# A change to a kernel

A Trainium2 kernel in raw Bass. Each change is traced through the code before it is run; then its result is given, and at the end why.

## The inputs

The reference program's inputs, by name, type and shape:

~~~text
x: float32 [4, 512, 128]
ctx_1024: float32 [4, 77, 128]
itok_BxS_0_255: int32 [4, 512]
mask_BxSxS2_if1: int32 [4, 512, 77]
mask_BxS2_bk0: bool [4, 77]
mask_SxS2_bk1: bool [512, 77]
L0_xattn_Wq: float32 [128, 128]
L0_xattn_bq: float32 [128]
L0_xattn_Wk: float32 [128, 128]
L0_xattn_bk: float32 [128]
L0_xattn_Wv: float32 [128, 128]
L0_xattn_bv: float32 [128]
L0_ffn_ln_g: float32 [128]
L0_ffn_ln_b: float32 [128]
L0_ffn_attn_w: float32 [128, 128]
L0_ffn_attn_b: float32 [128]
L0_ffn_gate_w: float32 [128, 8]
L0_ffn_w1: float32 [8, 128, 512]
L0_ffn_b1: float32 [8, 512]
L0_ffn_w2: float32 [8, 512, 128]
L0_ffn_b2: float32 [8, 128]
L0_ffn_next_w: float32 [128, 128]
L0_ffn_next_b: float32 [128]
L1_xattn_Wqkv: float32 [128, 384]
L1_xattn_bqkv: float32 [384]
L1_xattn_Wo: float32 [128, 128]
L1_xattn_bo: float32 [128]
L1_ffn_gate_w: float32 [8, 128]
L1_ffn_gate_proj_w: float32 [8, 256, 128]
L1_ffn_up_proj_w: float32 [8, 256, 128]
L1_ffn_down_proj_w: float32 [8, 128, 256]
L2_xattn_Wq: float32 [128, 128]
L2_xattn_bq: float32 [128]
L2_xattn_Wk: float32 [128, 128]
L2_xattn_bk: float32 [128]
L2_xattn_Wv: float32 [128, 128]
L2_xattn_bv: float32 [128]
L2_xattn_Wo: float32 [128, 128]
L2_xattn_bo: float32 [128]
L2_ffn_weight_q: int8 [128, 128]
L2_ffn_weight_scale: float32 [128]
L2_ffn_bias: float32 [128]
L3_xattn_Wqkv: float32 [4, 384, 128]
L3_xattn_bqkv: float32 [4, 384]
L3_xattn_Wo: float32 [4, 128, 128]
L3_xattn_bo: float32 [4, 128]
L3_xattn_Wq_c: float32 [4, 128, 128]
L3_xattn_Wkv_c: float32 [4, 256, 128]
L3_xattn_Wo_c: float32 [4, 128, 128]
L3_xattn_Wg: float32 [4, 512, 128]
L3_xattn_Wu: float32 [4, 512, 128]
L3_xattn_Wd: float32 [4, 128, 512]
L3_xattn_n1: float32 [4, 128]
L3_xattn_n2: float32 [4, 128]
L3_xattn_n3: float32 [4, 128]
L3_xattn_nf: float32 [128]
L3_ffn_router_w: float32 [128, 8]
L3_ffn_router_b: float32 [8]
L3_ffn_expert_w: float32 [8, 128, 128]
L3_ffn_expert_b: float32 [8, 128]
~~~

## The kernel

This version passes the check below. Parts that the changes do not touch are left out, as marked.

~~~python
import numpy as np
import concourse.bass as bass
from concourse import mybir
from contextlib import ExitStack
from itertools import zip_longest
P = 128
B, S, D = 4, 512, 128
NI = S // P
NT = B * NI
SC = 77
SK = SC + SC % 2
MASK_W = (SC + 3) // 4
G, HG, HR = 4, 4, 32
# ... lines 14 to 37 left out
ROW_W = 4 * P + E8
U_WK, U_WQ, U_WV, U_WO, U_BQ, U_BV, U_BO, U_W = 0, 512, 640, 768, 896, 1024, 1152, 1280
L_QKV, L_WO, L_BQKV, L_BO, L_ATT = 0, 384, 512, 896, 1024
# ... lines 41 to 46 left out
        self.idle, self.full, self.slots, self.holds, self.earlier = {}, {}, {}, {}, {}
# ... lines 48 to 65 left out
    def slot(self, ring, tile):
        if tile not in self.slots:
            if not self.idle[ring]:
                self.idle[ring].append(self.slots[self.full[ring].pop(0)][1])
            at = self.idle[ring].pop(0)
            self.earlier[tile] = self.holds.get((ring, at))
            self.holds[ring, at] = tile
            self.slots[tile] = ring, at
            self.full[ring].append(tile)
        return self.slots[tile][1]
    def freed(self, ring, tile):
        self.slot(ring, tile)
        return ("free", self.earlier[tile]) if self.earlier[tile] else None
class Marks:
    def __init__(self, table, engine):
        self.table, self.engine = table, engine
        self.known, self.latest = {}, None
    def made(self, name, *events):
        name = f"{self.engine}_{name}"
        self.latest = (name, self.table.step(name, 1, events))
        return self.table.sem(name), 1
    def landed(self, name, *events):
        self.table.step(name, 16, events)
        return self.table.sem(name), 16
    def own(self):
        return {self.latest[0]: self.latest[1]} if self.latest else {}
    def need(self, *events):
        out = {}
        for ev in events:
            if ev is None:
                continue
            for name, n in (ev if isinstance(ev, dict) else self.table.value.get(ev, {})).items():
                if self.known.get(name, 0) < n:
                    out[name] = max(n, out.get(name, 0))
        self.known.update(out)
        return [(self.table.sem(name), n) for name, n in out.items()]
class Rehearsal:
    def then_inc(self, *a):
        return self
# ... lines 105 to 121 left out
def beside(*phases):
    return [sum((part or [] for part in row), []) for row in zip_longest(*phases)]
UNITS = [
# ... lines 125 to 134 left out
def cross_steps(n):
    u = UNITS[n]
    def prepare(b):
        s = [[("stats", "u", n, b)]] if u["first"] else []
        s += [([("apply", "u", n, b)] if u["first"] else []) + [("kv_project", n, b)], [("kv_cut", n, b)],
              [("kv_spread", n, b, 0)], [("kv_spread", n, b, 2)] + ([("turn", "u", n, b)] if u["first"] else []),
              [("q_project", n, b)], [("q_cut", n, b)]]
        return s
    def scores(b):
        s = [[("q_turn", n, b, 0)]]
        for g in range(G):
            for half in range(2):
                s.append([("max", n, b, g, half)] + ([("q_full", n, b, g - 1)] if half and g else [])
                         + ([("q_turn", n, b, 1)] if g == 0 and half else []))
        return s
    def attend(b):
        tiles = [[("logits", n, b, k // 2, k % 2)] for k in range(2 * G)]
        tiles[2].insert(0, ("q_full", n, b, G - 1))
        tiles[3] += [("values", n, b, 0)]
        tiles[5] += [("values", n, b, 1)]
        tiles[6] += [("o_out", "u", n, b, 0)]
        tiles[7] += [("values", n, b, 2), ("o_turn", "u", n, b, 0)]
        return tiles + [[("o_norm", "u", n, b, 0)], [("values", n, b, 3)]]
    def finish(b):
        s = [[("o_out", "u", n, b, 1)], [("o_turn", "u", n, b, 1)], [("o_norm", "u", n, b, 1)], []]
        if u["proj"]:
# ... lines 161 to 167 stand in the diff
    for row, step in placed:
        rows[row].append(step)
    return rows
def self_steps(l):
# ... lines 172 to 204 stand in the diff
    first = [[[[("stats", "f0", 0, b)], [("apply", "f0", 0, b), ("stats", "f0", 1, b)], [("apply", "f0", 1, b)], [], [],
               [("turn", "f0", 0, b)], [("turn", "f0", 1, b)], [("f0_attn", b)]],
              [[("f0_hidden", b, i)] for i in range(NI)],
              [[("f0_down", b)], [], [("f0_next", b)]]] for b in range(B)]
    first[1][0] = beside(first[1][0], [[("masks1",)], [], [], [("mask_turn", "l1")]])
# ... lines 210 to 212 left out
    items = [[[[("f1_hidden", b, x, c)] for c in range(2)], [[("f1_down", b, x, i)] for i in range(2)],
              [[("f1_add", b, x)]]] for b in range(B) for x in range(E8)]
    items[0][0] = beside(items[0][0], [[("choose", k)] for k in range(3)])
    items[1][0] = beside(items[1][0], [[("admit", k)] for k in range(3)], [[("extras",)]])
    every += items + cross_steps(3)
    items = [[[[("stats", "f2", 0, b)], [("apply", "f2", 0, b), ("quantise", b)], [], [], [("turn", "f2", 0, b)]],
              [[("f2_matmul", b)]], [[("stats", "in", 0, b)], [("apply", "in", 0, b)]]] for b in range(B)]
    items[0][0] = beside(items[0][0], [[("clear",)]])
    every += items
    for l in range(NL):
        project, rotate, items = self_steps(l)
# ... lines 224 to 263 left out
def build(nc, io):
    F32, BF, I32, FR = mybir.dt.float32, mybir.dt.bfloat16, mybir.dt.int32, mybir.dt.float32r
    U8, I8 = mybir.dt.uint8, mybir.dt.int8
    ALU, ACT, AX = mybir.AluOpType, mybir.ActivationFunctionType, mybir.AxisListType
    ORDER = program_order()
    with ExitStack() as ctx:
        T = Table(nc, ctx)
        def sb(name, shape, dt=F32):
            return ctx.enter_context(nc.sbuf_tensor(name, shape, dt))
        def bufs(ring, n, make):
            T.ring(ring, n)
            return [make(i) for i in range(n)]
        A = sb("A", [P, 8192])
        w1 = A[:, 0:4096].rearrange("p (e f) -> p e f", e=E8)
        w2 = A[:, 4096:8192].rearrange("p (e c d) -> p e c d", e=E8, c=4)
        gate1 = A[:, 0:2048].rearrange("p (e h) -> p e h", e=E8)
# ... lines 280 to 288 stand in the diff
        x = sb("x", [P, NT, D])
        hT = sb("hT", [P, B, S])
        hn = bufs("hn", 2, lambda n: sb(f"hn{n}", [P, NI, D]))
# ... lines 292 to 298 stand in the diff
        bias_q_raw = sb("bias_q", [P, NT * SK // 2])
        bias_k_raw = sb("bias_k", [P, B * S // 2])
        bias_q = bias_q_raw[:, :].bitcast(BF).rearrange("p (t k) -> p t k", t=NT)
        bias_k = bias_k_raw[:, :].bitcast(BF).rearrange("p (b s) -> p b s", b=B)
        k_extra = bias_q_raw[:, 0:G * SK].rearrange("p (g k) -> p g k", g=G)
        qkv = sb("qkv", [P, NI, 3 * D])
        rope_b = sb("rope_b", [P, NI * 2 * D])
        cst = sb("cst", [P, CONST_W])
        ident_b = sb("ident_b", [P, P], BF)
        causal_b = sb("causal_b", [P, P], BF)
        cumul_b = sb("cumul_b", [P, 2 * P], BF)
        vec = sb("vec", [P, VEC_W])
        rows = sb("rows", [P, ROW_W])
# ... lines 312 to 314 left out
        ctxT = sb("ctxT", [P, B, SK])
        expert_b = sb("expert_b", [E8, D])
        wq8_words = sb("wq8", [P, D // 4], I32)
        wqb = sb("wqb", [P, D], BF)
        moments = bufs("moments", 3, lambda n: sb(f"moments{n}", [P, NI * 9]))
        rstd = bufs("rstd", 3, lambda n: sb(f"rstd{n}", [P, NI]))
        f2x = bufs("f2x", 2, lambda n: sb(f"f2x{n}", [P, 2 * NI + S // 2]))
# ... lines 322 to 328 stand in the diff
        acc = bufs("acc", 2, lambda n: ps(f"acc{n}", [P, S]))
        def const(name):
            a, w = CONST_COLS[name]
            return cst[:, a:a + w]
        ident = const("ident")
# ... lines 334 to 377 left out
        def sync(e):
            m = Marks(T, "sp")
            need, landed = m.need, m.landed
# ... lines 381 to 419 left out
            def f0_down(b):
                if b == B - 1:
                    for w in need(("f0_down", b)):
                        e.wait_ge(*w)
                    for dst, name in ((gate1, "gate1"), (up1, "up1"), (down1, "down1")):
                        e.dma_start(dst, io[name]).then_inc(*landed("load_experts1", ("experts1",)))
            def masks1():
# ... lines 427 to 429 left out
                e.dma_start(am_w, io["attn_mask"].rearrange("(i p) k -> p i k", p=P)).then_inc(*landed("load_masks1"))
                e.dma_start(pm_w, io["pad_mask"].partition_broadcast(P)).then_inc(*landed("load_masks1", ("masks1",)))
            def extras():
                for w in need(("values", 2, B - 1, G - 1)):
                    e.wait_ge(*w)
                e.dma_start(k_extra, io["k_extra"]).then_inc(*landed("load_extras", ("extras",)))
            def masks3(k):
                if k == 0:
# ... lines 438 to 440 left out
                    e.dma_start(seg_i, io["seg"]).then_inc(*landed("load_segments", ("segments",)))
            def out_project(kind, k, b):
                if kind == "s" and b == B - 1 and k + 1 < NL:
                    attention_weights(k + 1)
                elif kind == "s" and b == B - 1:
                    T.slot("att_w", ("att_w", NL))
                    for w in need(T.freed("att_w", ("att_w", NL))):
                        e.wait_ge(*w)
                    e.dma_start(att_w[:, 0:E8 * D], io["expert_w"]).then_inc(*landed("load_experts3", ("experts3",)))
# ... lines 450 to 470 stand in the diff
                yield
            for b in range(B):
# ... lines 473 to 475 left out
        def tensor(e):
            m = Marks(T, "pe")
# ... lines 478 to 484 stand in the diff
                for b in range(B):
                    tile = ("mask_turn", name, b)
                    s = wide[T.slot("wide", tile)]
                    for w in need(T.freed("wide", tile), ("mask_q", name)):
# ... lines 489 to 494 left out
                s = wide[T.slot("wide", tile)]
                ring, held = norm_of(kind, k, b)[4]
                src = hn[T.slot(ring, held)]
                for w in need(T.freed("wide", tile), ("quantised", b) if kind == "f2" else ("applied", kind, k, b)):
# ... lines 499 to 505 left out
                s = wide[T.slot("wide", tile)]
                for w in need(T.freed("wide", tile), ("unit", n)):
# ... lines 508 to 514 left out
                s = wide[T.slot("wide", tile)]
                for w in need(T.freed("wide", tile), ("turned", "u", n if UNITS[n]["first"] else n - 1, b)):
# ... lines 517 to 527 left out
            def q_turn(n, b, pair):
                tile, qt = ("q_turn", n, b, pair), cut_queries(("qt", n, b))
                s = wide[T.slot("wide", tile)]
                for w in need(T.freed("wide", tile), ("q_high", n, b), ("q_twin", n, b)):
# ... lines 532 to 541 left out
            def scores_max(n, b, g, half):
                masked, tile = UNITS[n]["masked"], ("max", n, b, g, half)
                s = wide[T.slot("wide", tile)]
                q = q_g[T.slot("q_g", ("q_g", n, b, g // 2))][:, g % 2, :]
                for w in need(T.freed("wide", tile)):
                    e.wait_ge(*w)
                for tt in range(2):
                    t = 2 * half + tt
                    bank = s[:, S * tt:S * tt + HG * SK].rearrange("p (i k) -> p i k", i=HG)
# ... lines 551 to 557 left out
                i_mm.then_inc(*made("scores", tile))
            def logits(n, b, g, hp):
                masked, tile = UNITS[n]["masked"], ("logits", n, b, g, hp)
                s = wide[T.slot("wide", tile)]
                q = q_g[T.slot("q_g", ("q_g", n, b, g // 2))][:, g % 2, :]
                for w in need(T.freed("wide", tile), ("mask_k", masked) if masked else None):
                    e.wait_ge(*w)
                for ii in range(2):
                    i = 2 * hp + ii
                    bank = s[0:SC, S * ii:S * ii + S]
                    if masked:
                        mm(bank, ident_b[0:SC, 0:SC], bias_k[0:SC, b, :], stop=False)
                    if ii == 0:
                        for w in need(("q_filled", n, b, g)):
                            e.wait_ge(*w)
                    i_mm = mm(bank, kx[:, i, g, SK * b:SK * b + SC], q[:, :], start=not masked)
                i_mm.then_inc(*made("logits", tile, *([("free", ("q_g", n, b, g // 2))] if hp and g % 2 else [])))
            def values(n, b, g):
                tile = ("o", "u", n, b, g // 2)
                a = acc[T.slot("acc", tile)]
                if g % 2 == 0:
                    for w in need(T.freed("acc", tile)):
                        e.wait_ge(*w)
                for w in need(("prob", n, b, g, 0), ("prob", n, b, g, 1)):
                    e.wait_ge(*w)
                for i in range(HG):
                    p = prob[T.slot("prob", ("prob", n, b, g, i // 2))]
                    at0 = head_at(g, i)
                    i_mm = mm(a[HR * i:HR * i + HR, :], vx[0:SC, b, at0:at0 + HR], p[0:SC, S * (i % 2):S * (i % 2) + S],
                              start=g % 2 == 0, stop=g % 2 == 1)
                i_mm.then_inc(*made("values", ("values", n, b, g), ("free", ("prob", n, b, g, 0)),
                                    ("free", ("prob", n, b, g, 1)), *([tile] if g % 2 else [])))
            def o_turn(kind, k, b, g):
                tile = ("o_turn", kind, k, b, g)
                s, src = wide[T.slot("wide", tile)], oT[T.slot("oT", ("oT", kind, k, b, g))]
                for w in need(T.freed("wide", tile), ("oT", kind, k, b, g)):
# ... lines 594 to 596 left out
                i_mm.then_inc(*made("o_turn", tile, ("free", ("oT", kind, k, b, g))))
            def out_turn(kind, k, b):
                tile = ("out_turn", kind, k, b)
                s, src = wide[T.slot("wide", tile)], o_tok[T.slot("o_tok", ("o_tok", kind, k, b))]
                for w in need(T.freed("wide", tile), ("o_norm", kind, k, b, G // 2 - 1)):
# ... lines 602 to 606 left out
                tile, held = ("out_project", kind, k, b), ("oT", kind, k, b, "out")
                s, src = wide[T.slot("wide", tile)], oT[T.slot("oT", held)]
# ... lines 609 to 612 left out
                for w in need(T.freed("wide", tile), held):
# ... lines 614 to 620 left out
                s, t = wide[T.slot("wide", tile)], prob[T.slot("prob", held)]
                for w in need(T.freed("wide", tile), ("turned", "f0", 1, b)):
# ... lines 623 to 626 left out
                s = wide[T.slot("wide", tile)]
                for w in need(T.freed("wide", tile), ("experts0",), ("f0_hT", b)):
# ... lines 629 to 634 left out
                s, h = wide[T.slot("wide", tile)], hid[T.slot("hid", held)]
                for w in need(T.freed("wide", tile), ("f0_gelu", b)):
# ... lines 637 to 645 left out
                s, y2 = wide[T.slot("wide", tile)], prob[T.slot("prob", ("f0_out", b))]
                for w in need(T.freed("wide", tile), ("f0_biased", b)):
# ... lines 648 to 653 left out
                s = wide[T.slot("wide", tile)]
                for w in need(T.freed("wide", tile), ("turned", "g1", 0, b)):
# ... lines 656 to 668 left out
                s = wide[T.slot("wide", tile)]
                for w in need(T.freed("wide", tile), ("experts1",), ("turned", "g1", 0, b)):
# ... lines 671 to 687 left out
                s = wide[T.slot("wide", tile)]
                qb = f2x[T.slot("f2x", ("f2", b))][:, 2 * NI:].bitcast(BF)
                for w in need(T.freed("wide", tile), ("turned", "f2", 0, b)):
# ... lines 691 to 696 left out
                s, wt = wide[T.slot("wide", tile)], att_w
                for w in need(T.freed("wide", tile), ("att_w", l), ("turned", "s", l, b)):
# ... lines 699 to 703 left out
            def qk_turn(l, b, g):
                tile = ("sqk_turn", l, b, g)
                s = wide[T.slot("wide", tile)]
                for w in need(T.freed("wide", tile), ("sq_cut", l, b), ("sk_cut", l, b)):
                    e.wait_ge(*w)
                turn_queries(s[:, 0:S], cut_queries(("sqt", l, b)), g)
# ... lines 710 to 725 stand in the diff
                for w in need(T.freed("acc", tile), ("smax_in", l, b, g)):
                    e.wait_ge(*w)
                turn_queries(a, cut_queries(("sqt", l, b)), g).then_inc(
                    *made("q_turn", tile, *([("free", ("sqt", l, b))] if g == G - 1 else [])))
            def self_logits(l, b, g, j, h0):
                tile = ("slogits", l, b, g, j, h0)
                s, qk = wide[T.slot("wide", tile)], q_g[T.slot("q_g", ("sq", l, b, g))]
                for w in need(T.freed("wide", tile), ("sq_filled", l, b, g)):
                    e.wait_ge(*w)
                for jj in (j,) if j < 2 else (2, 3):
                    for i in (h0, h0 + 1):
                        r, at0 = slice(HR * i, HR * i + HR), S * (i - h0) + (S // 2 if jj == 3 else 0)
                        i_mm = mm(s[:, at0:at0 + S - P * jj], qk[r, 1, P * jj:P * jj + P], qk[r, 0, P * jj:S])
                ends = [("free", ("sq", l, b, g))] if (j, h0) == (2, 2) else []
                i_mm.then_inc(*made("logits", tile, *ends))
            def self_values(l, b, g, j):
# ... lines 742 to 749 left out
                for i in range(HG):
# ... lines 751 to 755 left out
                    at1 = pitch * (i % 2) + at_key
                    p = prob[T.slot("prob", pb)][:, at1:at1 + S - P * j]
                    at0 = head_at(g, i)
# ... lines 759 to 761 left out
                    ends += [tile] + ([("free", ("vs", l, b))] if g == G - 1 else [])
# ... lines 763 to 765 left out
                s, wt = wide[T.slot("wide", tile)], ffn_w
                for w in need(T.freed("wide", tile), ("ffn_w", l), ("turned", "f3", l, b)):
# ... lines 768 to 815 left out
                        s = wide[T.slot("wide", tile)]
                        for w in need(T.freed("wide", tile) if half == 0 else None, ("experts3",)):
# ... lines 818 to 820 left out
            do = dict(mask_turn=mask_turn, turn=turn, kv_project=kv_project, q_project=q_project, q_turn=q_turn,
                      q_full=q_full, max=scores_max, logits=logits, values=values, o_turn=o_turn, out_turn=out_turn,
                      out_project=out_project, f0_attn=f0_attn, f0_hidden=f0_hidden, f0_down=f0_down, f0_next=f0_next,
# ... lines 824 to 831 left out
        def vector(e):
# ... lines 833 to 838 left out
            for i in range(HG):
                for g in range(G):
                    e.tensor_copy(kx[:, i, g, :], small[:, 0:1].broadcast_to([P, B * SK])).then_inc(*made("begin"))
            for w in need(("const",)):
                e.wait_ge(*w)
            e.tensor_copy(ident_b[:, :], ident).then_inc(*made("begin"))
            e.tensor_copy(causal_b[:, :], const("causal")).then_inc(*made("begin"))
            e.tensor_copy(cumul_b[:, 0:P], const("cumul")).then_inc(*made("begin"))
            e.memset(cumul_b[:, P:2 * P], 1.0).then_inc(*made("begin"))
            for w in need(("small",)):
                e.wait_ge(*w)
            e.tensor_copy(wqb[:, :], wq8_words[:, :].bitcast(I8)).then_inc(*made("begin"))
# ... lines 851 to 857 stand in the diff
            yield
            def stats(kind, k, b):
# ... lines 860 to 937 left out
            def kv_spread(n, b, i0):
# ... lines 939 to 941 left out
                for i in (i0, i0 + 1):
                    r = slice(HR * i, HR * i + HR)
                    e.scalar_tensor_tensor(out=kx[r, i, :, SK * b:SK * b + SK], in0=high[r],
                                           scalar=const("pick")[r, 1:2], in1=whole[r], op0=ALU.mult,
                                           op1=ALU.add).then_inc(*made("kv", *([("kv", n, b)] if i == HG - 1 else [])))
            def q_project(n, b):
# ... lines 948 to 951 left out
                e.tensor_tensor(qkv[:, :, 0:D], by_tile(s[:, 0:S]),
                                wt[:, U_BQ:U_BQ + D].unsqueeze(1).broadcast_to([P, NI, D]), ALU.add).then_inc(
                    *made("q", ("free", ("q_project", n, b)), *ends))
            def q_cut(n, b):
                dh = UNITS[n]["dh"]
                qt = cut_queries(("qt", n, b))
                src = qkv[:, :, 0:D].rearrange("p t (h r) -> p t h r", r=dh)[:, :, 0:16, :]
                for w in need(own(), T.freed("hid", ("qt", n, b))):
                    e.wait_ge(*w)
                high = qt[:, :, :, 0:dh]
                high_part(high, src).then_inc(*made("q", ("q_top", n, b)))
                for w in need(own()):
                    e.wait_ge(*w)
# ... lines 965 to 971 stand in the diff
                for w in need(own()):
                    e.wait_ge(*w)
                return e.tensor_tensor(v[:, :, :, MROW + 1], top, v[:, :, :, MROW], ALU.subtract)
            def scores_max(n, b, g, half):
                tile = ("max", n, b, g, half)
                s = wide[T.slot("wide", tile)]
# ... lines 978 to 981 left out
                e.tensor_reduce(maxima[g % 2][:, 2 * half:2 * half + 2, :], v, AX.X, ALU.max, negate=True).then_inc(
                    *made("max", ("free", tile)))
                if half == 1:
                    fill_maxima(cut_queries(("qt", n, b)), g).then_inc(*made("max_in", ("max_in", n, b, g)))
            def o_norm(kind, k, b, g):
                dh = UNITS[k]["dh"] if kind == "u" else 8
                tile, held = ("o_turn", kind, k, b, g), ("o_tok", kind, k, b)
                s, ot = wide[T.slot("wide", tile)], o_tok[T.slot("o_tok", held)]
# ... lines 990 to 999 left out
            def out_project(kind, k, b):
# ... lines 1001 to 1210 left out
                    e.tensor_copy(seg, seg_i).then_inc(*made("mask"))
                    for w in need(own()):
                        e.wait_ge(*w)
                    e.tensor_scalar(seg_lo, seg, -float(LOOKBACK), None, ALU.add).then_inc(*made("mask"))
# ... lines 1215 to 1224 left out
                    e.tensor_tensor(late, late, bq, ALU.max).then_inc(*made("mask"))
# ... lines 1226 to 1230 left out
            def qkv_project(l, b, half):
# ... lines 1232 to 1234 left out
                bias = wt[:, L_BQKV:L_BQKV + 3 * D].unsqueeze(1).broadcast_to([P, 2, 3 * D])
# ... lines 1236 to 1247 left out
            def cut_q(l, b):
                qt, src = cut_queries(("sqt", l, b)), rot[:, :, 0:16, :]
                for w in need(own(), T.freed("hid", ("sqt", l, b)), ("rotated", l, b)):
                    e.wait_ge(*w)
                high_part(qt[:, :, :, 0:PART], src).then_inc(*made("cut", ("sq_top", l, b)))
                for w in need(own()):
                    e.wait_ge(*w)
                e.tensor_tensor(qt[:, :, :, 2 * PART:3 * PART], src, qt[:, :, :, 0:PART], ALU.subtract).then_inc(
                    *made("cut", ("sq_cut", l, b)))
            def cut_k(l, b):
# ... lines 1258 to 1262 left out
                for w in need(own()):
                    e.wait_ge(*w)
                e.tensor_tensor(k_tok[:, :, :, PART:2 * PART], src, k_tok[:, :, :, 0:PART], ALU.subtract).then_inc(
# ... lines 1266 to 1285 stand in the diff
                for w in need(("f3_silu", l, b, c)):
                    e.wait_ge(*w)
                e.tensor_tensor(h[:, c, :], s[:, S:2 * S], h[:, c, :], ALU.mult).then_inc(
                    *made("f3_mul", ("f3_mul", l, b, c), ("free", ("f3_hidden", l, b, c))))
            def f3_add(l, b):
# ... lines 1291 to 1295 left out
            def m_route(b):
# ... lines 1297 to 1299 left out
                e.tensor_tensor(lg, acc[T.slot("acc", ("m_route", b))][:, 0:NI * E8].rearrange("p (i e) -> p i e", e=E8),
                                rows[:, R_RB:R_RB + E8].unsqueeze(1).broadcast_to([P, NI, E8]), ALU.add).then_inc(
# ... lines 1302 to 1333 left out
            do = dict(stats=stats, apply=apply, kv_project=kv_project, kv_cut=kv_cut, kv_spread=kv_spread,
# ... lines 1335 to 1338 left out
                      causal_max=causal_max, f3_hidden=f3_hidden, f3_add=f3_add, m_route=m_route, m_softmax=m_softmax,
# ... lines 1340 to 1342 left out
                    do[kind](*at)
                yield
# ... lines 1345 to 1355 stand in the diff
            def copy(out, src):
                return e.activation(out, src, ACT.Copy, bias=0.0, scale=1.0)
# ... lines 1358 to 1361 left out
                    s = wide[T.slot("wide", tile)]
                    for w in need(tile, ("values", after, B - 1, G - 1) if after is not None else None):
# ... lines 1364 to 1366 left out
            def turn(kind, k, b):
                tile, ends = ("turn", kind, k, b), []
                s = wide[T.slot("wide", tile)][:, 0:S]
                if kind == "f0":
                    held = ("f0_in", b)
                    t = prob[T.slot("prob", held)]
                    for w in need(tile, T.freed("prob", held) if k == 0 else None):
# ... lines 1374 to 1376 left out
                    else:
                        i_op = e.activation(t[:, S:2 * S], s, ACT.Identity, bias=vec[:, V_LNB:V_LNB + 1],
                                            scale=vec[:, V_LNG:V_LNG + 1])
# ... lines 1380 to 1383 left out
                else:
                    at0 = V_N1 + k if kind == "s" else V_N3 + k if kind == "f3" else V_N2 + k - 4 if k >= 4 else None
# ... lines 1386 to 1392 left out
                s = wide[T.slot("wide", tile)]
# ... lines 1394 to 1403 left out
            def logits(n, b, g, hp):
                tile, pb = ("logits", n, b, g, hp), ("prob", n, b, g, hp)
                s, p = wide[T.slot("wide", tile)], prob[T.slot("prob", pb)]
                for w in need(tile, T.freed("prob", pb)):
                    e.wait_ge(*w)
                e.activation(p[0:SC, :], s[0:SC, :], ACT.Exp, bias=0.0, scale=1.0).then_inc(
                    *made("exp", pb, ("free", tile)))
            def o_out(kind, k, b, g):
# ... lines 1412 to 1415 left out
            def out_turn(kind, k, b):
# ... lines 1417 to 1449 left out
            def qk_turn(l, b, g):
                tile, held = ("sqk_turn", l, b, g), ("sq", l, b, g)
                s = wide[T.slot("wide", tile)]
                for w in need(tile, T.freed("q_g", held)):
                    e.wait_ge(*w)
                copy(q_g[T.slot("q_g", held)][:, :, :].rearrange("p g s -> p (g s)"), s[:, :]).then_inc(
                    *made("q", ("sqk_copied", l, b, g), ("free", tile)))
# ... lines 1457 to 1462 left out
            def self_logits(l, b, g, j, h0):
                tile, pb = ("slogits", l, b, g, j, h0), ("sprob", l, b, g, j, h0)
                s, p = wide[T.slot("wide", tile)], prob[T.slot("prob", pb)]
                n, pitch = self_tile(j)
# ... lines 1467 to 1478 left out
            def m_softmax(b):
# ... lines 1480 to 1482 left out
                e.activation(pv, pv, ACT.Exp, bias=0.0, scale=1.0).then_inc(*made("exp", ("m_exp", b)))
# ... lines 1484 to 1488 left out
            do = dict(mask_turn=mask_turn, turn=turn, q_turn=q_turn, q_full=q_full, logits=logits, o_out=o_out,
                      out_turn=out_turn, f0_hidden=f0_hidden, f0_next=f0_next, choose=choose, f1_hidden=f1_hidden,
                      qk_turn=qk_turn, self_full=self_full, self_logits=self_logits, f3_hidden=f3_hidden,
# ... lines 1492 to 1496 left out
        def gpsimd(e):
            m = Marks(T, "pool")
            need, made, own = m.need, m.made, m.own
            e.memset(small[:, 0:1], 0.0).then_inc(*made("begin", ("blank",)))
            e.memset(vx[:, :, :], 0.0).then_inc(*made("begin"))
            for w in need(own()):
                e.wait_ge(*w)
            for b in range(B):
                e.memset(heads_of(vx[:, b, :])[:, :, :, VSUM], 1.0).then_inc(*made("begin"))
# ... lines 1506 to 1512 stand in the diff
                mo, held = moments[T.slot("moments", ("moments", kind, k, b))], ("rstd", kind, k, b)
                for w in need(own(), ("variance", kind, k, b), T.freed("rstd", held)):
                    e.wait_ge(*w)
                e.tensor_tensor(rstd[T.slot("rstd", held)][:, :], mo[:, 8 * NI:9 * NI], const("minus_half"),
                                ALU.pow).then_inc(*made("rstd", held))
            def q_cut(n, b):
                dh, qt = UNITS[n]["dh"], cut_queries(("qt", n, b))
                for w in need(own(), T.freed("hid", ("qt", n, b))):
                    e.wait_ge(*w)
                e.memset(qt[:, :, :, MROW:HR], 0.0).then_inc(*made("q"))
                for w in need(own(), ("q_top", n, b)):
                    e.wait_ge(*w)
                e.tensor_copy(qt[:, :, :, PART:PART + dh], qt[:, :, :, 0:dh]).then_inc(*made("q", ("q_twin", n, b)))
                if UNITS[n]["alibi"]:
                    for w in need(own()):
                        e.wait_ge(*w)
                    e.memset(qt[:, :, :, KROW:KROW + 1], 1.0).then_inc(*made("q"))
                    e.tensor_copy(qt[:, :, :, QROW], const("position").unsqueeze(2).broadcast_to([P, NI, 16])).then_inc(
                        *made("q", ("q_twin", n, b)))
            def out_project(kind, k, b):
                if kind == "u" and not UNITS[k]["bias_o"]:
                    return
                if kind == "u":
                    stream, v = UNITS[k]["stream"], UNITS[k]["v"] + 1
                    bias = unit_w[T.slot("unit_w", ("unit_w", k))][:, U_BO:U_BO + P]
                else:
                    stream, v = "y", 3 * k + 1
                    bias = att_w[:, L_BO:L_BO + P]
# ... lines 1541 to 1544 left out
                e.tensor_tensor(dst, dst, bias.unsqueeze(1).broadcast_to([P, NI, D]), ALU.add).then_inc(
# ... lines 1546 to 1552 left out
            def f0_next(b):
                dst, y2 = tiles(x, b), prob[T.slot("prob", ("f0_out", b))]
                for w in need(own(), ("f0_after", b)):
                    e.wait_ge(*w)
                e.tensor_tensor(dst, dst, by_tile(y2[:, S:2 * S]), ALU.add).then_inc(
                    *made("out", ("x", 2, b), ("free", ("f0_out", b))))
            def clear():
# ... lines 1560 to 1565 stand in the diff
                for buf in v_self:
                    for t in range(NI):
                        e.memset(heads_of(buf[:, t, :])[:, :, :, VSUM], 1.0).then_inc(*made("clear", ("cleared",)))
# ... lines 1569 to 1574 left out
            def masks3(k):
                if k == 0:
                    for w in need(own(), ("values", 3, B - 1, G - 1), ("kv", 3, B - 1)):
                        e.wait_ge(*w)
                    e.memset(bias_q[:, :, :], 0.0).then_inc(*made("mask", ("mask_cleared", "l3")))
            def rotate(l, b, k):
                qk = qkv[:, :, 0:2 * D].rearrange("p t (h r) -> p t h r", r=8)
                cs = const("cos").rearrange("p (t r) -> p t r", t=NI)
                sn = const("sin").rearrange("p (t r) -> p t r", t=NI)
                if k < 2:
                    before = ("sk_cut", l, b - 1) if b else ("kv", 3 + l, B - 1)
                    to, other = slice(4 * k, 4 * k + 4), slice(4 - 4 * k, 8 - 4 * k)
                    for w in need(("qkv_added", l, b, 0), ("qkv_added", l, b, 1), before):
                        e.wait_ge(*w)
                    e.tensor_tensor(rot[:, :, :, to], qk[:, :, :, other],
                                    sn[:, :, to].unsqueeze(2).broadcast_to([P, NI, 32, 4]), ALU.mult).then_inc(*made("rope"))
                elif k < 4:
                    t = slice(2 * k - 4, 2 * k - 2)
                    for w in need(own()):
                        e.wait_ge(*w)
                    e.tensor_tensor(qk[:, t], qk[:, t], cs[:, t].unsqueeze(2).broadcast_to([P, 2, 32, 8]),
                                    ALU.mult).then_inc(*made("rope"))
                else:
                    t = slice(2 * k - 8, 2 * k - 6)
                    for w in need(own()):
                        e.wait_ge(*w)
                    e.tensor_tensor(rot[:, t], rot[:, t], qk[:, t], ALU.add).then_inc(
                        *made("rope", *([("rotated", l, b)] if k == 5 else [])))
            def cut_q(l, b):
                qt = cut_queries(("sqt", l, b))
# ... lines 1605 to 1610 left out
            def cut_k(l, b):
# ... lines 1612 to 1789 left out
~~~

## The check

Each version is built for the chip and then run in the instruction-level simulator with its race detector on. The run must end, and the outputs must be finite and agree with the reference within bounds. A version can fail by a data race, a semaphore race, a deadlock, NaN or inf, wrong values, a read of memory that it has not written, or a refusal by the build. The simulator fills memory that was never written with NaN and refuses most reads of bytes that still belong to an earlier tile.

## Change 1, to the kernel above

~~~diff
--- before.py
+++ after.py
@@ -161,7 +161,7 @@
             return s + [[("out_turn", "u", n, b)], [("out_project", "u", n, b)], [("unit_end", n, b)]]
         return s + [[("add_o", n, b), ("unit_end", n, b)]]
     return [[prepare(b), scores(b), attend(b), finish(b)] for b in range(B)]
-CAUSAL_TILES = [[(1, 0), (1, 1)], [(0, 0), (2, 2)], [(2, 0), (2, 1)], [(3, 0), (3, 1)], [(3, 2), (3, 3)]]
+CAUSAL_TILES = [((0, 1, 2, 3), (1,)), ((0, 1), (2, 0)), ((2, 3), (2, 0)), ((0, 1), (3,)), ((2, 3), (3,))]
 SELF_ROWS = 10
 def in_rows(*placed):
     rows = [[] for _ in range(SELF_ROWS)]
@@ -172,33 +172,36 @@
     def project_in(b):
         return in_rows((0, ("stats", "s", l, b)), (2, ("apply", "s", l, b)), (4, ("turn", "s", l, b)),
                        (6, ("qkv", l, b, 0)), (8, ("qkv", l, b, 1)))
-    def rotate(b):
-        return in_rows(*[(row, ("rotate", l, b, k)) for k, row in enumerate((0, 1, 2, 3, 5, 6))])
+    def rotate(b, part):
+        return in_rows(*[(row, ("rotate", l, b, 3 * part + k)) for k, row in enumerate((1, 4, 7))])
     def prepare(b, g):
         if (b, g) == (0, 0):
             return in_rows((0, ("cut_q", l, b)), (1, ("cut_k", l, b)), (5, ("qk_turn", l, b, g)))
-        rows = in_rows((2 if g else 3, ("qk_turn", l, b, g)))
-        if g == 2 and b + 1 < B:
-            rows = beside(rows, project_in(b + 1))
-        elif g == 3 and b + 1 < B:
-            rows = beside(rows, rotate(b + 1), in_rows((8, ("cut_q", l, b + 1)), (9, ("cut_k", l, b + 1))))
+        rows = in_rows((8, ("qk_turn", l, b, g)))
+        if g == 0:
+            return beside(rows, in_rows((1, ("cut_q", l, b)), (3, ("cut_k", l, b))))
+        if b + 1 < B:
+            rows = beside(rows, project_in(b + 1) if g == 1 else rotate(b + 1, g - 2))
         return rows
     def scores(b, g):
-        return in_rows(*[(row, ("causal_max", l, b, g, k)) for k, row in enumerate((0, 1, 4, 6, 8))])
+        return in_rows(*[(row, ("causal_max", l, b, g, k)) for k, row in enumerate((0, 2, 4, 5, 6))])
     def attend(b, g):
-        logits, values = (lambda j, h0: ("self_logits", l, b, g, j, h0)), (lambda j: ("self_values", l, b, g, j))
-        return in_rows((1, ("self_full", l, b, g)), (3, logits(0, 0)), (3, logits(0, 2)), (5, logits(1, 0)),
-                       (5, logits(1, 2)), (6, values(0)), (7, logits(2, 0)), (7, logits(2, 2)), (8, values(1)),
-                       (9, values(2)))
+        logits = lambda j, h0: ("self_logits", l, b, g, j, h0)
+        return in_rows((0, ("self_full", l, b, g)), (3, logits(0, 2)), (5, logits(0, 0)), (6, logits(1, 2)),
+                       (8, ("self_values", l, b, g, 0)), (8, logits(1, 0)))
     def finish(b, g):
-        s = [(1, ("self_values", l, b, g, 3))]
+        logits, values = (lambda h0: ("self_logits", l, b, g, 2, h0)), (lambda j: ("self_values", l, b, g, j))
+        s = [(0, logits(2)), (1, logits(0)), (1, values(1)), (3, values(2)), (4, values(3))]
         if g % 2:
-            s += [(2, ("o_out", "s", l, b, g // 2)), (4, ("o_turn", "s", l, b, g // 2)), (5, ("o_norm", "s", l, b, g // 2))]
+            s += [(5, ("o_out", "s", l, b, g // 2)), (7, ("o_turn", "s", l, b, g // 2)), (7, ("o_norm", "s", l, b, g // 2))]
         if g == G - 1:
-            s += [(7, ("out_turn", "s", l, b)), (9, ("out_project", "s", l, b))]
+            s += [(9, ("out_turn", "s", l, b))]
         return in_rows(*s)
-    items = [[prepare(b, g), scores(b, g), attend(b, g), finish(b, g)] for b in range(B) for g in range(G)]
-    return project_in(0), [rotate(0)], items
+    def project_out(b):
+        return in_rows((1, ("out_project", "s", l, b)))
+    items = [[prepare(b, g), scores(b, g), attend(b, g), finish(b, g)] + ([project_out(b)] if g == G - 1 else [])
+             for b in range(B) for g in range(G)]
+    return project_in(0), [in_rows(*[(row, ("rotate", l, 0, row)) for row in range(6)])], items
 def program_order():
     every = cross_steps(0) + [[[]]]
     every[1][0] = beside(every[1][0], [[], [], [], [("mask_turn", "l0")]])
@@ -280,9 +283,9 @@
         up1 = A[:, 2048:4096].rearrange("p (e h) -> p e h", e=E8)
         down1 = A[:, 4096:6144].rearrange("p (e c d) -> p e c d", e=E8, c=2)
         k_tok = A[:, 0:2048].rearrange("p (t h r) -> p t h r", t=NI, h=16)
-        v_self = bufs("v_self", 2, lambda n: A[:, 1536 * n + 2048:1536 * n + 3584].rearrange("p (t c) -> p t c", t=NI))
         y = A[:, 6144:8192].rearrange("p (t d) -> p t d", t=NT)
-        k_self = bufs("k_self", 2, lambda n: sb(f"k_self{n}", [P, HG, S], FR))
+        v_self = bufs("v_self", 3, lambda n: (A[:, 1536 * n + 2048:1536 * n + 3584] if n < 2 else sb("v_third", [P, 1536])[:, :])
+                      .rearrange("p (t c) -> p t c", t=NI))
         unit_w = bufs("unit_w", 2, lambda n: sb(f"unit_w{n}", [P, U_W]))
         att_w = bufs("att_w", 1, lambda n: sb("att_w", [P, L_ATT]))[0]
         ffn_w = bufs("ffn_w", 1, lambda n: sb("ffn_w", [P, L_FFN]))[0]
@@ -292,7 +295,7 @@
         kx = sb("kx", [P, HG, G, B * SK], FR)
         vx = sb("vx", [P, B, 8 * VPAIR])
         q_g = bufs("q_g", 4, lambda n: sb(f"q_g{n}", [P, 2, S], FR))
-        prob = bufs("prob", 4, lambda n: sb(f"prob{n}", [P, 2 * S]))
+        prob = bufs("prob", 6, lambda n: sb(f"prob{n}", [P, 2 * S]))
         oT = bufs("oT", 2, lambda n: sb(f"oT{n}", [P, S]))
         o_tok = bufs("o_tok", 2, lambda n: sb(f"o_tok{n}", [P, NI, D]))
         hid = bufs("hid", 2, lambda n: sb(f"hid{n}", [P, 4, S]))
@@ -322,7 +325,7 @@
         recip = sb("recip", [P, NI * 2 * HG])
         comb = sb("comb", [P, NT, E8])
         small = sb("small", [P, 16])
-        maxima = [sb(f"maxima{n}", [P, NI + 2, HG]) for n in range(2)]
+        maxima = [sb(f"maxima{n}", [P, NI, HG]) for n in range(2)]
         def ps(name, shape):
             return ctx.enter_context(nc.psum_tensor(name, shape, F32))
         wide = bufs("wide", 3, lambda n: ps(f"wide{n}", [P, 2 * S]))
@@ -450,21 +453,13 @@
             def f3_add(l, b):
                 if b == B - 1 and l + 1 < NL:
                     ffn_weights(l + 1)
-            def qk_turn(l, b, g):
-                qk, kk = q_g[T.slot("q_g", ("sq", l, b, g))], k_self[T.slot("k_self", ("sk", l, b, g))]
-                for w in need(("sqk_copied", l, b, g), T.freed("k_self", ("sk", l, b, g))):
-                    e.wait_ge(*w)
-                for i in range(HG):
-                    r = slice(HR * i, HR * i + HR)
-                    e.dma_start(kk[r, i, :].bitcast(F32), qk[r, 1, :].bitcast(F32)).then_inc(
-                        *landed(f"spread{T.slot('k_self', ('sk', l, b, g))}", *([("sk_spread", l, b, g)] if i == HG - 1 else [])))
             def m_store(b):
                 for w in need(("x", 10, b)):
                     e.wait_ge(*w)
                 e.dma_start(io["out"][b].rearrange("(i p) d -> p i d", p=P), tiles(x, b)).then_inc(
                     *landed(f"out{b}", ("stored", b)))
             do = dict(unit_end=unit_end, f0_down=f0_down, masks1=masks1, extras=extras, masks3=masks3,
-                      out_project=out_project, f3_add=f3_add, qk_turn=qk_turn, m_store=m_store)
+                      out_project=out_project, f3_add=f3_add, m_store=m_store)
             for kind, *at in ORDER:
                 if kind in do:
                     do[kind](*at)
@@ -478,7 +473,7 @@
             need, made = m.need, m.made
             def mm(out, lhsT, rhs, start=True, stop=True, turn=False):
                 return e.matmul(out, lhsT, rhs, start=start, stop=stop, is_transpose=turn)
-            for w in need(("const",), ("small",), ("begun", "act"), ("begun", "dve"), ("begun", "pool")):
+            for w in need(("const",), ("small",), ("begun", "dve"), ("begun", "pool")):
                 e.wait_ge(*w)
             yield
             def mask_turn(name):
@@ -710,16 +705,23 @@
                 turn_queries(s[:, S:2 * S], k_tok, g).then_inc(*made("q_turn", tile))
             def causal_max(l, b, g, k):
                 tile = ("smax", l, b, g, k)
-                s = wide[T.slot("wide", tile)]
-                q, kk = q_g[T.slot("q_g", ("sq", l, b, g))][:, 0, :], k_self[T.slot("k_self", ("sk", l, b, g))]
-                for w in need(T.freed("wide", tile), ("sqk_copied", l, b, g), ("sk_spread", l, b, g)):
-                    e.wait_ge(*w)
-                for c, (t, j) in enumerate(CAUSAL_TILES[k]):
-                    bank = s[:, S * c:S * c + S].rearrange("p (i k) -> p i k", i=HG)
-                    i_mm = mm(bank, q[:, P * t:P * t + P], kk[:, :, P * j:P * j + P], stop=t != j)
-                    if t == j:
-                        i_mm = mm(bank, ident_b[:, :], causal_b[:, :].unsqueeze(1).broadcast_to([P, HG, P]), start=False)
-                i_mm.then_inc(*made("scores", tile, *([("free", ("sk", l, b, g))] if k == len(CAUSAL_TILES) - 1 else [])))
+                s, qk = wide[T.slot("wide", tile)], q_g[T.slot("q_g", ("sq", l, b, g))]
+                heads_in, blocks = CAUSAL_TILES[k]
+                pitch = 2 * S // len(heads_in)
+                for w in need(T.freed("wide", tile), ("sqk_copied", l, b, g)):
+                    e.wait_ge(*w)
+                at0 = 0
+                for t in blocks:
+                    for n, i in enumerate(heads_in):
+                        r, at1 = slice(HR * i, HR * i + HR), pitch * n + at0
+                        mm(s[:, at1:at1 + P * t + P], qk[r, 0, P * t:P * t + P], qk[r, 1, 0:P * t + P], stop=False)
+                    at0 += P * t + P
+                for c in range(2):
+                    bank = s[:, S * c:S * c + S].rearrange("p (i k) -> p i k", i=NI)
+                    corners = {(1,): bank[:, 1:4:2, :], (2, 0): bank[:, 2:4, :], (3,): bank[:, 3:4, :]}[blocks]
+                    n = {(1,): 2, (2, 0): 2, (3,): 1}[blocks]
+                    i_mm = mm(corners, ident_b[:, :], causal_b[:, :].unsqueeze(1).broadcast_to([P, n, P]), start=False)
+                i_mm.then_inc(*made("scores", tile))
             def self_full(l, b, g):
                 tile = ("sq_full", l, b, g)
                 a = acc[T.slot("acc", tile)]
@@ -851,7 +853,7 @@
             for n in range(8):
                 e.tensor_scalar(ubs[:, n, :], ub[:, n, :], const("kscale4" if n in (1, 2) else "kscale8"), None,
                                 ALU.mult).then_inc(*made("begin", ("begun", "dve")))
-            for w in need(own(), ("begun", "act"), ("begun", "pool"), ("mask",)):
+            for w in need(own(), ("begun", "pool"), ("mask",)):
                 e.wait_ge(*w)
             e.tensor_scalar(bias_q[:, :, 0:SC], mask_raw, 0.0, NEG, ALU.is_equal, ALU.mult).then_inc(
                 *made("mask", ("mask_q", "l0"), ("free", raw0)))
@@ -965,7 +967,7 @@
                 e.tensor_tensor(qt[:, :, :, 2 * PART:2 * PART + dh], src, high, ALU.subtract).then_inc(
                     *made("q", ("q_high", n, b)))
             def fill_maxima(qt, g):
-                v, top = qt[:, :, HG * g:HG * g + HG, :], maxima[g % 2][:, 0:NI, :]
+                v, top = qt[:, :, HG * g:HG * g + HG, :], maxima[g % 2][:, :, :]
                 for w in need(own()):
                     e.wait_ge(*w)
                 high_part(v[:, :, :, MROW], top).then_inc(*made("max_in"))
@@ -1266,20 +1268,17 @@
                     *made("cut", ("sk_cut", l, b)))
             def causal_max(l, b, g, k):
                 tile, top = ("smax", l, b, g, k), maxima[g % 2]
-                s = wide[T.slot("wide", tile)][:, :]
+                s = wide[T.slot("wide", tile)]
+                heads_in, blocks = CAUSAL_TILES[k]
+                h, at0 = slice(heads_in[0], heads_in[-1] + 1), 0
+                v = s[:, :].rearrange("p (i k) -> p i k", i=len(heads_in))
                 for w in need(tile):
                     e.wait_ge(*w)
-                if k == 1:
-                    e.tensor_reduce(top[:, 0:3:2, :], s.rearrange("p (c i k) -> p c i k", c=2, i=HG), AX.X, ALU.max,
-                                    negate=True).then_inc(*made("max", ("free", tile)))
-                else:
-                    at0 = {0: 1, 2: 4, 3: 3, 4: 5}[k]
-                    e.tensor_reduce(top[:, at0, :], s.rearrange("p (c i k) -> p i c k", c=2, i=HG), AX.XY, ALU.max,
-                                    negate=True).then_inc(*made("max", ("free", tile)))
-                if k == 4:
-                    for w in need(own()):
-                        e.wait_ge(*w)
-                    e.tensor_tensor(top[:, 2:4, :], top[:, 2:4, :], top[:, 4:6, :], ALU.min).then_inc(*made("max_in"))
+                for t in blocks:
+                    e.tensor_reduce(top[:, t, h], v[:, :, at0:at0 + P * t + P], AX.X, ALU.max, negate=True).then_inc(
+                        *made("max", *([("free", tile)] if t == blocks[-1] else [])))
+                    at0 += P * t + P
+                if k == len(CAUSAL_TILES) - 1:
                     fill_maxima(cut_queries(("sqt", l, b)), g).then_inc(*made("max_in", ("smax_in", l, b, g)))
             def f3_hidden(l, b, c):
                 s, h = wide[T.slot("wide", ("f3_hidden", l, b, c))], hid[T.slot("hid", ("f3_hid", l, b))]
@@ -1345,11 +1344,6 @@
         def scalar(e):
             m = Marks(T, "act")
             need, made = m.need, m.made
-            for w in need(("blank",)):
-                e.wait_ge(*w)
-            for n in range(2 * HG):
-                e.activation(k_self[n // HG][:, n % HG, :], small[:, 0:1].broadcast_to([P, S]), ACT.Copy, bias=0.0,
-                             scale=1.0).then_inc(*made("begin", ("begun", "act")))
             for w in need(("const",), ("small",), ("begun", "dve"), ("begun", "pool")):
                 e.wait_ge(*w)
             yield
@@ -1506,7 +1500,7 @@
             for buf in o_tok:
                 e.memset(buf[:, :, :], 0.0).then_inc(*made("begin"))
             e.memset(bias_q[:, :, :], 0.0).then_inc(*made("begin", ("begun", "pool")))
-            for w in need(("const",), ("small",), ("begun", "act"), ("begun", "dve")):
+            for w in need(("const",), ("small",), ("begun", "dve")):
                 e.wait_ge(*w)
             yield
             def stats(kind, k, b):
@@ -1560,6 +1554,7 @@
                 for w in need(own(), ("f1_down", B - 1, E8 - 1)):
                     e.wait_ge(*w)
                 e.memset(A[:, 0:5120], 0.0).then_inc(*made("clear"))
+                e.memset(v_self[2], 0.0).then_inc(*made("clear"))
                 for w in need(own()):
                     e.wait_ge(*w)
                 e.memset(k_tok[:, :, :, MROW:MROW + 2], 1.0).then_inc(*made("clear"))
~~~

### Trace

1. Hunks in order.
- `CAUSAL_TILES` goes from (t, j) pairs to (heads, blocks). `wide` tiles are affected.
- `self_steps` reorders the rows. `("self_logits", ..., 2, 2)` now comes before `(2, 0)`, and `out_project` gets a phase of its own.
- `v_self` grows to 3 buffers with `v_third`, and `k_self` is removed.
- `prob` goes from 4 to 6, and `maxima` loses two rows.
- The sync `qk_turn` with its `spread` DMAs and semaphores is removed.
- PE, DVE, ACT and Pool drop `("begun", "act")`, and the ACT zero fill is removed.
- PE `causal_max` now multiplies 32-row slices of `qk` straight into `wide`, then adds mask corners.
- DVE `causal_max` reduces per block, and `fill_maxima` takes all of `maxima`.
- Pool `clear` adds a memset of `v_self[2]`.

2. Space, bytes per partition. Removed: `k_self` 2 x 4 x 512 x 4 = 16384, and `maxima` 2 x 2 x 4 x 4 = 64. Added: `v_third` 1536 x 4 = 6144, and `prob` 2 x 1024 x 4 = 8192. The net is 2112 bytes less, so there is no space fault.

3. Removed startup. `("begun", "act")` was made only by the `k_self` fill, and all four printed waits on it are gone. ACT still waits for `const`, `small`, `dve` and `pool`. No printed reader of `sk_spread` or `k_self` remains. Closed.

4. `v_third`: is it written before it is read? `e.memset(v_self[2], 0.0)` precedes `need(own())`. The later loop `for buf in v_self` sets VSUM in all three and makes `cleared`. The v columns are written by the qkv path, whose lines are left out but index `v_self` by slot. Taking each item one step after the last and each phase one step after the previous, batch b+1 projects at step 4b+1, while b-1 finishes at 4b+2. Three live buffers are needed and three exist.

5. `prob` under that same pipeline. Six tiles per g are made: (0,2) row 3, (0,0) row 5, (1,2) row 6, (1,0) row 8, then (2,2) row 0 and (2,0) row 1. Values 0 is at row 8, 1 at row 1, 2 at row 3, 3 at row 4. The next g needs its first slot at row 3, and values 0 has gone by. Its third slot is needed at row 6, after values 1, and its fifth at the following row 0, after values 3. No cycle appears.

6. Early free of `q_g`? The unchanged line `ends = [("free", ("sq", l, b, g))] if (j, h0) == (2, 2) else []` now fires before tile (2,0), which still reads `qk`. The next writer of that slot is ACT's `qk_turn`, or its `q_turn` where the cross unit follows, which comes at least one row later. ACT has by then executed its own `self_logits` (2,0), which waits with `need(tile, ...)` on that PE tile's final matmul. The Trainium skill (TensorE page) says matmuls complete in program order, so that increment covers its reads. The annotation is stale, but the write is ordered by the ACT wait.

7. `k_tok` and `rot`. `rotate(b+1)` k = 0..5 runs in rows 1, 4, 7 of g = 2 and g = 3, after `qkv` at rows 6 and 8 of g = 1. `cut_q` and `cut_k` for b+1 follow at rows 1 and 3 of the next item. `before` is `sk_cut` of b-1, already made. The waits inside `cut_k` are left out. `qk_turn(b, 3)` is at row 8, ahead of that `cut_k` in order. `acc` allocation depends on left-out Table lines, so no claim is made on it.

8. PE `causal_max`, k = 0: heads (0,1,2,3), blocks (1,), `pitch = 2 * S // 4 = 256`.
- n = 0: r = 0:32, output columns 0:256, bank 0.
- n = 1: r = 32:64, columns 256:512, bank 0 again.
- n = 2: r = 64:96, columns 512:768, bank 1.
- n = 3: r = 96:128, columns 768:1024, bank 1.

Every output covers all 128 partitions. Do two row tiles then write one bank at once? `mm(s[:, at1:...], qk[r, 0, ...], qk[r, 1, ...], stop=False)` is issued back to back with nothing between. Row groups 0 and 1 are different row tiles. The Trainium skill (PSUM page) says two TensorE writes from different row tiles of one tiling mode into one bank and quadrant collide, with software responsible for ordering. The single entry wait covers only `wide` being free and `sqk_copied`. In-order completion does not prevent overlap while streaming. Nothing closes this.

9. The other k. k = 1: heads (0,1), pitch 512. t = 2 puts head 0 at 0:384 and head 1 at 512:896; t = 0 puts head 0 at 384:512 and head 1 at 896:1024. Each bank sees one row group. k = 2 does the same for heads 2 and 3. k = 3 and 4 fill one bank per head. The corner matmul has K = 128 and uses every row group, so it is not a disjoint row tile. `self_logits` uses `S * (i - h0)`, which gives one head per bank, so the conflict is confined to k = 0, which occurs for every (l, b, g).

10. Written bits. Each head matmul keeps the default `start=True`. In k = 0, head 1's start clears bank 0's bits, including head 0's columns 128:256. The corner matmul with `start=False` on `bank[:, 1:4:2, :]` then overwrites head 0's diagonal block and adds to head 1's. Likewise head 2's in bank 1. In k = 1 and 2, the t = 0 start clears the bits of t = 2, so columns 256:384 are overwritten too. Those maxima see 0 or the mask in place of the diagonal scores.

11. Do those wrong maxima reach the output? They feed only `fill_maxima`, and the row maximum is subtracted before `Exp`, which a normalisation by the VSUM column cancels. A substitute of at least 0 stays harmless while scores are moderate. It would overflow only when a diagonal score exceeds the rest by tens. That is a lesser hazard.

12. DVE side. k = 0: v is [P, 4, 256], reduced to `top[:, 1, 0:4]`. k = 1: v is [P, 2, 512], with 0:384 to `top[:, 2, 0:2]` and 384:512 to `top[:, 0, 0:2]`. k = 2 does heads 2:4, and k = 3, 4 do t = 3. All 16 entries are written, and `free` is on the last block. `fill_maxima` begins with `need(own())`. Closed.

13. Weighing. The unordered row-tile writes of step 8 are met first, at the first `("causal_max", 0, 0, 0, 0)`, and recur on every schedule. The lost bits of step 10 mostly cancel, leaving wrong values a weaker forecast. The forecast is a PSUM bank conflict in k = 0. The remaining doubt is whether back-to-back matmuls of different row tiles count as concurrent in the check.

Verdict before the run: it fails with a data race (chance of passing: 40 in 100).

### Result

The version failed with a data race.

~~~text
PsumBankConflict: PSUM bank conflict (core 0): PE WRITE(wide1) and the earlier PE WRITE(wide1) both use PSUM bank 2, partitions 0-31, and nothing orders them: the earlier instruction is PE instruction #2759 and engine PE is only synchronized with PE instructions through #2758. PSUM collision: two Tensor Engine matmuls from different row tiles (stationary operands at SBUF partitions 0 and 32, tiling mode 32x128) write the same PSUM bank quadrant (partitions 0-127 and 0-127) without ordering. The PE array runs different row tiles of one tiling mode concurrently; on trn2 this is NRT error 1004 (PSUM_COLLISION) at 4 or more fp32 columns per matmul and silently wrong sums at 1-2 columns.
Prior Instruction I-3643 :  PE Matmult wait:S[act_q]>=97 out=[dt.float32@wide1_set:[[1024, 128], [1, 256]]] in=[dt.float32r@q_g0_set+512:[[1024, 32], [1, 256]], dt.float32r@q_g0_set+128:[[1024, 32], [1, 128]]] start_tensor_calc=True stop_tensor_calc=False is_transpose=False tile_size=(32, 128) tile_position=(0, 0) 
Current Instruction I-3644 :  PE Matmult out=[dt.float32@wide1_set+256:[[1024, 128], [1, 256]]] in=[dt.float32r@q_g0_set+33280:[[1024, 32], [1, 256]], dt.float32r@q_g0_set+32896:[[1024, 32], [1, 128]]] start_tensor_calc=True stop_tensor_calc=False is_transpose=False tile_size=(32, 128) tile_position=(32, 0) 
~~~

## Trying a fix

Step 8 found this: I-3643 (position (0, 0), wide1 columns from 0) and I-3644 (position (32, 0), offset 256) are heads 0 and 1 sharing PSUM bank 2. Block 1 needs one head per bank; step 10's lost written bits are mended beside it.

~~~diff
--- before.py
+++ after.py
@@ -162,5 +162,5 @@
         return s + [[("add_o", n, b), ("unit_end", n, b)]]
     return [[prepare(b), scores(b), attend(b), finish(b)] for b in range(B)]
-CAUSAL_TILES = [((0, 1, 2, 3), (1,)), ((0, 1), (2, 0)), ((2, 3), (2, 0)), ((0, 1), (3,)), ((2, 3), (3,))]
+CAUSAL_TILES = [((0, 1), (1,)), ((2, 3), (1,)), ((0, 1), (2, 0)), ((2, 3), (2, 0)), ((0, 1), (3,)), ((2, 3), (3,))]
 SELF_ROWS = 10
 def in_rows(*placed):
@@ -185,5 +185,5 @@
         return rows
     def scores(b, g):
-        return in_rows(*[(row, ("causal_max", l, b, g, k)) for k, row in enumerate((0, 2, 4, 5, 6))])
+        return in_rows(*[(row, ("causal_max", l, b, g, k)) for k, row in enumerate((0, 1, 2, 4, 5, 6))])
     def attend(b, g):
         logits = lambda j, h0: ("self_logits", l, b, g, j, h0)
@@ -715,10 +715,11 @@
                     for n, i in enumerate(heads_in):
                         r, at1 = slice(HR * i, HR * i + HR), pitch * n + at0
-                        mm(s[:, at1:at1 + P * t + P], qk[r, 0, P * t:P * t + P], qk[r, 1, 0:P * t + P], stop=False)
+                        mm(s[:, at1:at1 + P * t + P], qk[r, 0, P * t:P * t + P], qk[r, 1, 0:P * t + P],
+                           start=t == blocks[0], stop=False)
                     at0 += P * t + P
                 for c in range(2):
                     bank = s[:, S * c:S * c + S].rearrange("p (i k) -> p i k", i=NI)
-                    corners = {(1,): bank[:, 1:4:2, :], (2, 0): bank[:, 2:4, :], (3,): bank[:, 3:4, :]}[blocks]
-                    n = {(1,): 2, (2, 0): 2, (3,): 1}[blocks]
+                    corners = {(1,): bank[:, 1:2, :], (2, 0): bank[:, 2:4, :], (3,): bank[:, 3:4, :]}[blocks]
+                    n = {(1,): 1, (2, 0): 2, (3,): 1}[blocks]
                     i_mm = mm(corners, ident_b[:, :], causal_b[:, :].unsqueeze(1).broadcast_to([P, n, P]), start=False)
                 i_mm.then_inc(*made("scores", tile))
~~~

Every tile now holds two heads at pitch 512, so each bank takes head matmuls from one row tile only. The first block alone clears the bits; the corner matmul then adds to every diagonal. DVE's reduction follows the table and still fills all 16 entries. One more `wide` tile passes per group, freed by DVE at once, with no new storage. The remaining risk is a fault hidden in the reordered pipeline or its left-out lines. Chance of passing: 66 in 100.

The patched version deadlocked.

~~~text
DeadlockException: Deadlock detected!
simulate(): machine quiescent with 9 timeline(s) still parked — deadlock:
  Core 0: PE waits for ACT, ACT waits for PE.
  Core 0: PE is stuck at I-5404 (EventSemaphore, just before kernel.py:475): act_o (Sem132) is 54 and must be >= 55. ACT I-21715 (Activation, kernel.py:1352) would add 1, but comes 4 instructions after I-21709, where ACT is stuck; 85 more instructions would add to it.
  Core 0: ACT is stuck at I-21709 (Activation, kernel.py:1352): pe_q_turn (Sem124) is 136 and must be >= 137. PE I-5408 (Matmult, kernel.py:475) would add 1, but comes 4 instructions after I-5404, where PE is stuck; 183 more instructions would add to it.
[cut]
~~~

### A second try, on top of the first

The first fault is gone; one it hid now shows. PE waits for act_o >= 55, ACT for pe_q_turn >= 137. Likely, counting 96 + 32 turns before unit 4, turn 137 is `q_full` of its batch 1, group 0. One step per item, as in step 5, puts it in row 4 beside the last self group's `finish`. `values` took the second `acc` buffer in row 3, but the change moved `o_out` from row 2 to 5. So PE waits for a later ACT copy, and ACT for that turn. The seam needs the self output released first. The new `project_out` phase, row 1, likely also falls after row 0's `stats` of cross batch 3. Moving `o_out` alone would leave that; an empty item between self and cross cures both.

~~~diff
--- before.py
+++ after.py
@@ -202,5 +202,5 @@
     items = [[prepare(b, g), scores(b, g), attend(b, g), finish(b, g)] + ([project_out(b)] if g == G - 1 else [])
              for b in range(B) for g in range(G)]
-    return project_in(0), [in_rows(*[(row, ("rotate", l, 0, row)) for row in range(6)])], items
+    return project_in(0), [in_rows(*[(row, ("rotate", l, 0, row)) for row in range(6)])], items + [[[]]]
 def program_order():
     every = cross_steps(0) + [[[]]]
~~~

The empty item puts cross attention one step later. Its first `values` then takes an `acc` buffer after the last self `o_out`, and `q_full` in row 4 needs only the other buffer. Cross batch 3 starts a step after `project_out`. No storage is added, and the same form of empty item already follows `cross_steps(0)`. The risk lies in left-out scheduling lines that may index the items from their end, and in faults further on. Chance of passing: 64 in 100.

The patched version passed the check.

The run confirms that the collision and the deadlock are gone, for the simulator only, as the patched version was not run on a chip. The retiling cures the collision. The empty item adds more order than the buffers need and gives up one step of overlap between self and cross attention. Its placing, the 96 + 32 count and the `project_out` hazard rest on left-out scheduling lines. Starting cross `values` after row 5 may be another place; that was not run, and it would leave the order of `project_out` as it was. No run tests the `start` line alone.

## Why change 1 failed

The deciding rule is stated by the message and by the Trainium skill's PSUM page: different row tiles of one tiling mode must not write one bank and quadrant at once, and software must order them. A chip would be harmed too, with error 1004 at this width. The original was protected by full-height operands, `kk[:, :, P * j:P * j + P]`.

The second fault follows another rule: a buffer's next user must not stand, in program order, before the operation that frees it when that operation's engine first waits for the user. On the same reading of the left-out scheduling lines, the old rows released the self output, in row 2, before cross `values` took a buffer in row 3.

The trace in hindsight. The forecast was right, and step 8 decided it. The message settles step 13's doubt whether back-to-back row tiles count as concurrent.

Step 3 is false in "all four printed waits on it are gone": three waits named `("begun", "act")`, on PE, DVE and Pool. ACT lost the fill that made the event, with the wait for `blank` before it. Step 7 is false in "`before` is `sk_cut` of b-1": for `rotate(b+1)` it is `sk_cut` of b, made in that batch's first group, at row 3, or at row 1 for batch 0, so the order still holds.

Step 7 left `acc` open, and the deadlock of the first try lay there, likely where the last self group meets the next cross unit. No step followed the new rows across that seam.

Step 10's second fault is real by the PSUM page, but no run isolates it. The patched version lacks it, through `start=t == blocks[0]` and one head per bank. Step 4 leans on left-out qkv lines. Step 6's early `free` mark is unchanged in the patched version, which passed.

To carry over. When a change replaces full-height matmuls by slices of 32 or 64 partitions, compute each output's bank from its column offset, and check that different row tiles of one tiling mode never write the same bank and quadrant without ordering. Where several such matmuls fill one bank, also check which of them carries `start`. When the change moves rows of a pipeline as well, follow each buffer's release across the seam into the next stage.
